# A change to a kernel

A Trainium2 kernel in raw Bass. Each change is traced through the code before it is run; then its result is given, and at the end why.

## The inputs

From the reference program:

~~~python
kernel_name = 'mk_conv_attn_hybrid_d2_conv_nhwc768_r4_8cf580'
~~~

The reference program's inputs, by name, type and shape:

~~~text
x: float32 [4, 16, 16, 192]
L0_conv_in_proj_w: float32 [192, 192]
L0_conv_conv_w: float32 [96, 1, 3, 3]
L0_conv_conv_b: float32 [96]
L0_conv_x_proj_w: float32 [4, 44, 96]
L0_conv_dt_projs_w: float32 [4, 96, 12]
L0_conv_dt_projs_b: float32 [4, 96]
L0_conv_A_logs: float32 [384, 16]
L0_conv_Ds: float32 [384]
L0_conv_out_norm_g: float32 [96]
L0_conv_out_norm_b: float32 [96]
L0_conv_out_proj_w: float32 [192, 96]
L1_attn_w_qkv: float32 [576, 192]
L1_attn_b_qkv: float32 [576]
L1_attn_w_proj: float32 [192, 192]
L1_attn_b_proj: float32 [192]
L1_attn_projection: float32 [64, 16]
L1_ffn_Wq: float32 [192, 192]
L1_ffn_bq: float32 [192]
L1_ffn_Wk: float32 [192, 192]
L1_ffn_bk: float32 [192]
L1_ffn_Wv: float32 [192, 192]
L1_ffn_bv: float32 [192]
L1_ffn_Wr: float32 [192, 12]
L1_ffn_br: float32 [12]
L1_ffn_Wo: float32 [192, 192]
L1_ffn_bo: float32 [192]
L1_ffn_ln_g: float32 [192]
L1_ffn_ln_b: float32 [192]
~~~

## The kernel

This version passes the check below. Parts that the changes do not touch are left out, as marked.

~~~python
from contextlib import ExitStack
import concourse.bass as bass
from concourse import mybir
F32 = mybir.dt.float32
BF16 = mybir.dt.bfloat16
ALU = mybir.AluOpType
ACT = mybir.ActivationFunctionType
AX_X = mybir.AxisListType.X
P = 128
IMAGES, SIDE, CH = 4, 16, 192
L = SIDE * SIDE
HALVES = 2
IMG = IMAGES // HALVES
TOK = IMG * L
TILES = TOK // P
CK = CH // 2
DI, NS, RANK, DIRS = 96, 16, 12, 4
GRP = P // NS
UNITS = DI // GRP
CHUNK = 32
CHUNKS = DI // CHUNK
PER_CHUNK = CHUNK // GRP
XROWS = RANK + 2 * NS
GN_SIZE = CH // 32
HEADS, HD, FEAT, TOPK = 12, 16, 64, 6
HPC = CK // HD
PAIRS = HEADS // 2
KERNEL_EPS = 0.001
PER_ROUND = TOPK // 2
RING = 3
SLOTS = 3
STATE_SLOTS = 4
Y_LAG = 3
SOFTPLUS_LINEAR = 40.0
SERIES_BELOW = 0.0025
LAG = 1
PRE_RAW, PRE_CLIP, PRE_EXP, PRE_SERIES, PRE_LN = -4, -3, -2, -1, -1
PRE_MAX, PRE_MAX_SERIES, PRE_INP = 0, 1, 2
PRE_HI, PRE_REST, PRE_MID, PRE_LO = (2, 3), (4, 5), (5, 6), (6, 6)
LOG_MAX = 82.0
CONST2 = 3 + 1 + HPC + TOPK
ONES = 9
BEHIND = (0, 0, 0, 6)
FIRST_STEP = 4
ADD_Y = 3
ACC_ROWS = IMG * (SIDE + 2) - 2
SCANS = HALVES * DIRS
SLOT_COUNT = SCANS * UNITS
FINAL_RING = 8
ATTN_STEPS = (["yT", "yn", "gT", "o", "tn", "tT", "q0", "q1", "q2", "kv00", "kv01", "kv10", "kv11", "cx", "at", "aT",
               "p", "un", "hT", "lg", "cr"])
HEAD_STEPS = ["s0", "t0", "s1", "w0", "t1", "w1"]
FFN_STEPS = ["wqk", "wv", "fq", "fk", "fv"] + HEAD_STEPS + ["fo", "rn"]
WEIGHT_STEPS = (["w_out", "w_pbd"] + [f"w_qk{i}{rc}{c}" for i in range(2) for rc in range(2) for c in range(2)]
                + ["w_v", "w_proj", "w_f0", "w_f1", "w_f2"])
PE_COST = {"q0": 2.4, "q1": 2.4, "q2": 2.4, "kv00": 2.3, "kv01": 2.3, "kv10": 2.3, "kv11": 2.3, "cx": 3, "at": 3.5, "wqk": 2,
           "wv": 2, "fq": 2.4, "fk": 1.6, "fv": 2, "o": 3, "p": 3, "lg": 4, "s0": 2.5, "s1": 2.5, "t0": 2.5, "t1": 2.5}
PE_COST_ELSE = 1.5
PE_ROOM = 4.0
FRONT_BESIDE = ((1, "xh"), (8, "conv0"), (16, "conv1"), (19, "silu"), (21, "z"))
WEIGHTS_FIRST = 14
UNITS_AFTER = {step: 1 for step in ("q0", "q1", "q2", "kv00", "kv01", "kv10", "wqk", "wv", "fq", "fk")}
UNITS_AFTER_ELSE = 2
NO_PRODUCT = {"yn", "tn", "un", "rn", "conv0", "conv1", "silu"}
def side_work():
    beside = [[] for _ in range(SLOT_COUNT)]
    for at, step in FRONT_BESIDE:
        beside[at].append((step, 1))
    for i, step in enumerate(WEIGHT_STEPS):
        beside[WEIGHTS_FIRST + 2 * i].append((step, 0))
    steps = ATTN_STEPS + FFN_STEPS
    done, ready = [0, 0], [DIRS * UNITS + FIRST_STEP, DIRS * UNITS + FIRST_STEP + 1]
    for u in range(DIRS * UNITS, SLOT_COUNT):
        held = 0.0
        for n in (0, 1):
            if ready[n] > u or done[n] >= (len(steps) if n == 0 else done[0]):
                continue
            step = steps[done[n]]
            if step in HEAD_STEPS and n % IMG:
                continue
            if held and held + PE_COST.get(step, PE_COST_ELSE) > PE_ROOM:
                continue
            held += PE_COST.get(step, PE_COST_ELSE)
            beside[u].append((step, n))
            done[n] += 1
            ready[n] = u + UNITS_AFTER.get(step, UNITS_AFTER_ELSE)
    at = {step: i for i, step in enumerate(steps)}
    done += [0, 0]
    rest = []
    while min(done) < len(steps):
        for n in range(IMAGES):
            if done[n] == len(steps) or (n and done[n - 1] < min(len(steps), done[n] + 1 + BEHIND[n])):
                continue
            if n >= IMG and (done[n] == at["tT"] and done[n - IMG] <= at["fv"] or done[n] == at["un"] and done[n - IMG] <= at["fo"]):
                continue
            rest.append((steps[done[n]], n))
            done[n] += 1
    return beside, rest
def products(step, n):
    if step in NO_PRODUCT:
        return []
    if step in WEIGHT_STEPS:
        return [step]
    if step in HEAD_STEPS:
        heads = range(int(step[1]), TOPK, 2)
        return {"s": [f"s{n}{j}" for j in heads], "t": [f"pt{n}{j}" for j in heads], "w": [f"pv{n}"] * (step == "w0")}[step[0]]
    return [f"{step}_{n}"]
def preparing(u, at):
    n = (u - at) // UNITS + 1
    if u == 0 and at < 0:
        return 1
    return n if (u - at) % UNITS == 0 and 1 <= n < SCANS and (at >= 0 or n > 1) else None
def ring_plan():
# ... lines 114 to 117 left out
            names.append(f"d{preparing(u, PRE_RAW)}")
        for item in beside[u]:
            names += products(*item)
    early = len(names)
    for item in rest:
        names += products(*item)
    plan, held = {}, [0] * FINAL_RING
    for i, name in enumerate(names):
        at = i % RING if i < early else (i - early) % FINAL_RING
        plan[name] = (i, at, held[at])
        held[at] += 1
    return plan
def hybrid_kernel(nc, x, in_proj_w, conv_w, conv_b, x_proj_w, dt_w, dt_b, A_logs, Ds, norm_g, norm_b, out_proj_w,
                  w_qkv, b_qkv, w_proj, b_proj, projection, Wq, bq, Wk, bk, Wv, bv, Wr, br, Wo, bo, ln_g, ln_b, out):
    ring = ring_plan()
    x_d = x.rearrange("b h w c -> (b h w) c").rearrange("(t p) c -> p t c", p=P)
    out_d = out.rearrange("b h w c -> (b h w) c").rearrange("(t p) c -> p t c", p=P)
    with ExitStack() as ctx:
        ctx.enter_context(nc.allow_non_contiguous_dma(reason="small parameter vectors"))
        def sb(name, shape, dt=F32):
            return ctx.enter_context(nc.sbuf_tensor(name, shape, dt))
        def shared(name, *tenants):
            def words(shape, dt):
                n = 1
                for d in shape[1:]:
                    n *= d
                return n * (2 if dt == BF16 else 4) // 4
# ... lines 145 to 159 left out
        def sem(name):
            return ctx.enter_context(nc.semaphore(name))
        step_bc = [ctx.enter_context(nc.psum_tensor(f"step_bc{i}", [P, TOK], F32)) for i in range(2)]
        inp_bc = [ctx.enter_context(nc.psum_tensor(f"inp_bc{i}", [P, TOK], F32)) for i in range(2)]
        y_acc = ctx.enter_context(nc.psum_tensor("y_acc", [P, TOK], F32))
        banks = [ctx.enter_context(nc.psum_tensor(f"ring{i}", [P, TOK], F32)) for i in range(RING)]
        banks += step_bc + inp_bc + [y_acc]
        def bank(name):
            return banks[ring[name][1]]
# ... lines 169 to 208 left out
        prob = [sb("prob0", [P, PER_ROUND, 2, L]), prob1]
        probT = [sb("probT0", [P, PER_ROUND, 2, L]), probT1]
        fq = [sb("fq0", [CK, 2, L])]
        fk = [sb(f"fk{i}", [CK, L]) for i in range(IMG)]
        fv = [sb(f"fv{i}", [P, 2, TOPK, 2 * HD]) for i in range(IMG)]
# ... lines 214 to 218 left out
        cT = [cT0, sb("cT1", [CK + 1, L])]
# ... lines 220 to 223 left out
        spl = sb("spl", [DI, TOK])
# ... lines 225 to 264 left out
        rank = sb("rank", [1, IMG, HEADS])
        val = sb("val", [1, IMG, 3, HEADS])
        msum = sb("msum", [1, IMG, HEADS])
        col = sb("col", [CK, 3, 2, IMG])
        hot = sb("hot", [CK, 2, 2, IMG, TOPK])
        nmax = [sb(f"nmax{i}", [P, PER_ROUND, 2]) for i in range(2)]
        psum_row = [sb(f"psum_row{i}", [P, PER_ROUND, 2]) for i in range(2)]
        prec = [sb(f"prec{i}", [P, PER_ROUND, 2]) for i in range(2)]
        gn_banks = [step_bc[0], step_bc[1], inp_bc[0], inp_bc[1]]
        S = {n: sem("s_" + n) for n in (
            "w_in w_xp w_alog w_small w_gb w_qkv w_proj w_ffn w_wo w_bo zeroed const const2 ones ident filled repl small neg_a "
            "gn_turned gn_stats gn_dev gn_var gn_eps gn_rsqrt gn_bias xn padded z_kept gate_e gate_s conv conv_e xs0 xs "
            "a_exp raw b_there c_there sp_t sp_s sp_l sp_max sp_in sp_exp sp_ln step hi rest mid lo stack bc_step bc_inp decay drive state outp y_mm y_ev y_part "
            "stat_y agg_y eps_y rsqrt_y norm_y gate stat_t agg_t eps_t rsqrt_t norm_t ctx_lo a_rec att "
            "stat_u agg_u eps_u rsqrt_u norm_u router_in logit_eq rank slot_of vals val_rows hot sel "
            "stat_r agg_r eps_r rsqrt_r norm_r wsel_zero fin"
        ).split()}
        S["outd"] = [sem(f"s_outd{b}") for b in range(IMG)]
        S["x"] = [sem(f"s_x{h}") for h in range(HALVES)]
        for n in ("key", "prob_max", "prob", "prob_rec", "prob_divided", "weighed"):
            S[n] = [sem(f"s_{n}{i}") for i in range(2)]
        free = [sem(f"s_free{i}") for i in range(FINAL_RING)]
        beside, rest = side_work()
        def fetched(eng, name):
            eng.wait_ge(S["filled"], ring[name][0] + 1)
        def reuse(eng, name):
            _, at, held = ring[name]
            if held:
                eng.wait_ge(free[at], held)
        def taken(eng, name):
            eng.wait_ge(freed(name), ring[name][2] + 1)
        def freed(name):
            return free[ring[name][1]]
        def round_of(n, j):
            return n // IMG * 2 + j % 2, j // 2, n // IMG * TOPK + j % 2 * PER_ROUND + j // 2
        def round_before(n, j):
            return (n, j - 1) if j % 2 else (n - IMG, j + 1) if n >= IMG else None
        def key_count(n, step):
            return 4 * (n // IMG) + 2 * int(step[2]) + int(step[3]) + 1
# ... lines 304 to 334 left out
            def repeat(n, at, dst, gone, there):
                if n >= 2:
                    sp.wait_ge(S[gone], UNITS * (n - 1))
                for c in range(GRP):
                    sp.dma_start(dst[c * NS:(c + 1) * NS, n % 2, :], bc[at:at + NS, :]).then_inc(S[there], 16)
# ... lines 340 to 360 left out
        def _(pool):
# ... lines 362 to 390 left out
            def inv_sqrt(dst, src, ready, count, done):
                pool.wait_ge(S[ready], count)
                g.tensor_tensor(dst, src, neg_half[0:dst.shape[0], 0:dst.shape[1]], ALU.pow).then_inc(S[done], 1)
# ... lines 394 to 403 left out
            for i in range(HPC):
                g.affine_select(out=dmatch[:], in_=dmatch[:], pattern=[[-1, HD]], compare_op=ALU.not_equal,
                                fill=1.0, base=-HD * i, channel_multiplier=1).then_inc(S["const2"], 1)
                pool.wait_ge(S["const2"], 5 + i)
            for j in range(TOPK):
                g.memset(slot_no[:, j:j + 1], float(j)).then_inc(S["const2"], 1)
            def orders(h):
                pool.wait_ge(S["xs0"], IMG * (h + 1))
                grid = xs[:, h, 0, :].rearrange("p (b y x) -> p b x y", b=IMG, x=SIDE)
                rows = xs[:, h, 0, :].rearrange("p (b l) -> p b l", b=IMG)
                for b in range(IMG):
                    g.tensor_copy(xs[:, h, 1, b * L:(b + 1) * L].rearrange("p (x y) -> p x y", x=SIDE),
                                  grid[:, b, :, :]).then_inc(S["xs"], 1)
                g.tensor_copy(xs[:, h, 2, :].rearrange("p (b l) -> p b l", b=IMG), rows[:, :, ::-1]).then_inc(S["xs"], 1)
                for b in range(IMG):
                    g.tensor_copy(xs[:, h, 3, b * L:(b + 1) * L].rearrange("p (x y) -> p x y", x=SIDE),
                                  grid[:, b, ::-1, ::-1]).then_inc(S["xs"], 1)
            def series(n):
                pool.wait_ge(S["sp_exp"], n + 1)
                if n > 0:
                    pool.wait_ge(S["sp_max"], n)
                g.tensor_scalar(sps[:], spe[:], -0.5, 1.0, ALU.mult, ALU.add).then_inc(S["sp_t"], 1)
                pool.wait_ge(S["sp_t"], n + 1)
                g.tensor_tensor(sps[:], sps[:], spe[:], ALU.mult).then_inc(S["sp_s"], 1)
            def left_of_mid(n, i):
                pool.wait_ge(S["mid"], 2 * n + i + 1)
                g.tensor_tensor(lo[:, i, :], step2[:, i, :], mid[:, i, :], ALU.subtract).then_inc(S["lo"], 1)
            def weigh(u):
                n, g12 = u // UNITS, u % UNITS
                if g12 == 0:
                    pool.wait_ge(S["c_there"], 16 * GRP * (n + 1))
                pool.wait_ge(S["state"], u + 1)
                if u >= SLOTS:
                    pool.wait_ge(S["y_mm"], u - SLOTS + 1)
                g.tensor_tensor(outp[:, u % SLOTS, :], state[:, u % STATE_SLOTS, :], c_rep[:, n % 2, :],
                                ALU.mult).then_inc(S["outp"], 1)
            def divide_by_sum(n, j):
                p = n % IMG
                _, i, count = round_of(n, j)
                pool.wait_ge(S["prob_rec"][p], count + 1)
                for q in range(2):
                    g.tensor_scalar(prob[p][:, i, q, :], prob[p][:, i, q, :], prec[p][:, i, q:q + 1], None,
                                    ALU.mult).then_inc(S["prob_divided"][p], 1)
            def side(step, n):
                h, b = n // IMG, n % IMG
                ts = slice(2 * b, 2 * b + 2)
                if step == "silu":
                    orders(n)
                for at, (tag, where) in enumerate((("y", "yT"), ("t", "o"), ("u", "p"), ("r", "fo"))):
                    if step == where:
                        inv_sqrt(rs[:, at, ts], mv[:, at, ts, 1], "eps_" + tag, n + 1, "rsqrt_" + tag)
                if step == "yn":
                    pool.wait_ge(S["norm_y"], 3 * (n + 1))
                    g.tensor_tensor(yn[:, ts, :], yn[:, ts, :], z[:, h, ts, :], ALU.mult).then_inc(S["gate"], 1)
                if step in ("t0", "t1"):
                    for j in range(int(step[1]), TOPK, 2):
                        divide_by_sum(n, j)
                if step == "rn":
                    pool.wait_ge(S["norm_r"], 4 * (n + 1))
                    g.tensor_tensor(res[:, ts, :], res[:, ts, :], x_tok[:, 2 * n:2 * n + 2, :], ALU.add).then_inc(S["fin"], 1)
            series(0)
            left_of_mid(0, 0)
            left_of_mid(0, 1)
# ... lines 467 to 483 left out
        def _(act):
            a = nc.scalar
            def evac(name, *copies):
                fetched(act, name)
                for dst, src in copies:
                    ins = a.copy(dst, src)
                ins.then_inc(freed(name), 1)
            a.preload_act_table_set("natural_log_exp_and_others")
            evac("w_in", (inT[:].rearrange("p a b -> p (a b)"), bank("w_in")[0:CK, 0:2 * CH]))
# ... lines 493 to 499 left out
            def group_normed(h):
                for c in range(2):
                    for b in range(IMG):
                        s = c * IMAGES + h * IMG + b
                        a.activation(xnT[:, c, h * TOK + b * L:h * TOK + (b + 1) * L],
                                     gn_banks[2 * h + c][0:CK, b * L:(b + 1) * L],
                                     ACT.Identity, bias=gbi[:, s:s + 1], scale=grs[:, s:s + 1]).then_inc(S["xn"], 1)
            def front(step, h):
                if step == "xh":
                    if h:
                        act.wait_ge(S["conv"], 9 * h)
                    evac(f"xh_{h}", *[(xpad[:, b, 1:SIDE + 1, 1:SIDE + 1],
                                       bank(f"xh_{h}")[0:DI, b * L:(b + 1) * L].rearrange("p (y x) -> p y x", y=SIDE))
                                      for b in range(IMG)])
                if step == "z":
                    src = bank(f"z_{h}")[:, 0:TILES * DI].rearrange("p (t c) -> p t c", t=TILES)
                    fetched(act, f"z_{h}")
                    a.copy(z[:, h, :, :], src).then_inc(S["z_kept"], 1)
                    if h:
                        act.wait_ge(S["gate_s"], h)
                    a.activation(ze[:], src, ACT.Exp, scale=-1.0).then_inc(freed(f"z_{h}"), 1)
                    taken(act, f"z_{h}")
                    a.activation(ze[:], ze[:], ACT.Ln, bias=1.0).then_inc(S["gate_e"], 1)
                    act.wait_ge(S["gate_e"], 2 * h + 1)
                    a.activation(ze[:], ze[:], ACT.Exp, scale=-1.0).then_inc(S["gate_e"], 1)
                if step == "silu":
                    act.wait_ge(S["conv"], 9 * (h + 1))
                    if h:
                        act.wait_ge(S["xs0"], IMG * h)
                    for b in range(IMG):
                        a.activation(sg[:, b * L:(b + 1) * L], conv_out[b], ACT.Exp, scale=-1.0).then_inc(S["conv_e"], 1)
                    act.wait_ge(S["conv_e"], 4 * h + 2)
                    a.activation(sg[:], sg[:], ACT.Ln, bias=1.0).then_inc(S["conv_e"], 1)
                    act.wait_ge(S["conv_e"], 4 * h + 3)
                    a.activation(sg[:], sg[:], ACT.Exp, scale=-1.0).then_inc(S["conv_e"], 1)
# ... lines 535 to 554 left out
            def pre_raw(n):
                fetched(act, f"d{n}")
                if n > 0:
                    act.wait_ge(S["lo"], 2 * n)
                a.activation(step2[:, 0, :], bank(f"d{n}")[0:DI, :], ACT.Identity,
                             bias=dtb[:, n % DIRS:n % DIRS + 1]).then_inc(S["raw"], 1)
                if n > 0:
                    act.wait_ge(S["b_there"], 16 * GRP * n)
                    act.wait_ge(S["c_there"], 16 * GRP * n)
                a.copy(bc[DI:, :], bank(f"d{n}")[DI:, :]).then_inc(freed(f"d{n}"), 1)
            def pre_softplus(n):
                act.wait_ge(S["sp_in"], n + 1)
                if n > 0:
                    act.wait_ge(S["sp_s"], n)
                a.activation(spe[:], spl[:], ACT.Exp).then_inc(S["sp_exp"], 1)
                act.wait_ge(S["sp_exp"], n + 1)
                a.activation(spl[:], spe[:], ACT.Ln, bias=1.0).then_inc(S["sp_ln"], 1)
            def pre_hi(n, i):
                act.wait_ge(S["step"] if i else S["sp_max"], n + 1)
                if n > 0:
                    act.wait_ge(S["stack"], 16 * 9 * n)
                a.copy(hi[:, i, :], step2[:, i, :]).then_inc(S["hi"], 1)
            def pre_mid(n, i):
                act.wait_ge(S["rest"], 2 * n + i + 1)
                a.copy(mid[:, i, :], step2[:, i, :]).then_inc(S["mid"], 1)
            def expo(u):
                act.wait_ge(S["bc_step"], u + 1)
                if u >= SLOTS:
                    act.wait_ge(S["state"], u - SLOTS + 1)
                at = u % (DIRS * UNITS)
                a.activation(decay[:, u % SLOTS, :, 1:L],
                             step_bc[u % 2][:, :].rearrange("p (b l) -> p b l", b=IMG)[:, :, 1:L],
                             ACT.Exp, scale=a_neg[:, at:at + 1]).then_inc(S["decay"], 1)
            def turned_probs(n, j):
                p, i = n % IMG, j // 2
                if j % 2:
                    fetched(act, f"pv{n}")
                elif n >= IMG:
                    act.wait_ge(S["weighed"][p], n // IMG)
                name = f"pt{n}{j}"
                evac(name, (probT[p][:, i, :, :].rearrange("p a b -> p (a b)"), bank(name)[:, :]))
            def exp_scores(n, j):
                p = n % IMG
                _, i, count = round_of(n, j)
                name = f"s{n}{j}"
                act.wait_ge(S["prob_max"][p], count + 1)
                before = round_before(n, j)
                if before:
                    fetched(act, "pt%d%d" % before)
                for q in range(2):
                    a.activation(prob[p][:, i, q, :], bank(name)[:, q * L:(q + 1) * L], ACT.Exp,
                                 bias=nmax[p][:, i, q:q + 1],
                                 accum_out=psum_row[p][:, i, q:q + 1]).then_inc(S["prob"][p] if q == 0 else freed(name), 1)
            def side(step, n):
                h, b = n // IMG, n % IMG
                name = f"{step}_{n}"
                img = slice(b * L, (b + 1) * L)
                p = b
                if step in WEIGHT_STEPS:
# ... lines 614 to 622 left out
                elif step == "hT":
                    fetched(act, name)
                    for c in range(2):
                        a.activation(hT[0:CK, c, img], bank(name)[0:CK, c * L:(c + 1) * L], ACT.Copy,
                                     accum_out=rin[0:CK, c, b:b + 1]).then_inc(S["router_in"] if c == 0 else freed(name), 1)
                elif step[:2] == "kv":
                    t, j = 2 * b + int(step[2]), int(step[3])
                    fetched(act, name)
                    act.wait_ge(S["key"][b], key_count(n, step))
                    a.copy(v1[:, t, j * HPC:(j + 1) * HPC, 0:HD],
                           bank(name)[:, HPC * FEAT:HPC * FEAT + CK].rearrange("p (h d) -> p h d", d=HD)).then_inc(freed(name), 1)
                elif step == "cx":
                    fetched(act, name)
                    src = bank(name)[:, 0:PAIRS * 2 * (HD + 1)].rearrange("p (i d) -> p i d", i=PAIRS)
                    a.copy(cbd[0:FEAT, b, :, 0:HD + 1], src[0:FEAT, :, 0:HD + 1]).then_inc(S["ctx_lo"], 1)
                    a.copy(cbd[FEAT:P, b, :, HD + 1:], src[FEAT:P, :, HD + 1:]).then_inc(freed(name), 1)
                elif step == "wqk":
                    if h:
# ... lines 641 to 661 left out
                elif step == "fv":
                    act.wait_ge(S["ones"], ONES)
                    src = bank(name)[:, 0:2 * CK].rearrange("p (t i e d) -> p t i e d", t=2, e=2, d=HD)
                    dst = fv[p][:].rearrange("p t (i e) c -> p t i e c", e=2)
                    evac(name, *[(dst[:, t, :, e, e * HD:(e + 1) * HD], src[:, t, :, e, :]) for t in range(2) for e in range(2)])
                elif step in ("s0", "s1"):
                    for j in range(int(step[1]), TOPK, 2):
                        exp_scores(n, j)
                elif step in ("t0", "t1"):
                    for j in range(int(step[1]), TOPK, 2):
                        turned_probs(n, j)
            pre_raw(0)
            pre_softplus(0)
            front("z", 0)
            for i in range(2):
                pre_hi(0, i)
            for i in range(2):
                pre_mid(0, i)
            act.wait_ge(S["neg_a"], 1)
            act.wait_ge(S["ones"], ONES)
            for u in range(SLOT_COUNT):
                expo(u)
# ... lines 684 to 699 left out
        def _(dve):
            v = nc.vector
            v.memset(decay[:], 0.0).then_inc(S["ones"], 1)
            v.memset(tT[CK:CK + 1, :, :], 1.0).then_inc(S["ones"], 1)
            for i in range(IMG):
                v.memset(fv[i][:], 0.0).then_inc(S["ones"], 1)
                v.memset(cT[i][CK:CK + 1, :], 1.0).then_inc(S["ones"], 1)
            v.memset(v1[:, :, :, HD:HD + 1], 1.0).then_inc(S["ones"], 1)
            v.memset(cbd[:], 0.0).then_inc(S["ones"], 1)
            v.memset(rin[CK:CK + 1, :, :], float(L)).then_inc(S["ones"], 1)
            for i in range(4):
                h, c = i // 2, i % 2
                dve.wait_ge(S["gn_turned"], i + 1)
                for b in range(IMG):
                    v.bn_stats(gst[:, c * IMAGES + h * IMG + b, :], gn_banks[i][0:CK, b * L:(b + 1) * L]).then_inc(S["gn_stats"], 1)
# ... lines 715 to 717 left out
            fetched(dve, "w_alog")
            v.tensor_scalar(a_log[:], bank("w_alog")[:, 0:DIRS * UNITS], LOG_MAX, None, ALU.min).then_inc(freed("w_alog"), 1)
            fetched(dve, "gm")
            dve.wait_ge(S["gn_stats"], 16)
            v.tensor_copy(gmean[:], bank("gm")[0:CK, 0:8]).then_inc(freed("gm"), 1)
            taken(dve, "gm")
            v.tensor_tensor(gdv[:], gmv[:, :, 0], gmean[:], ALU.subtract).then_inc(S["gn_dev"], 1)
            dve.wait_ge(S["gn_dev"], 1)
            v.tensor_tensor(gsq[:], gdv[:], gdv[:], ALU.mult).then_inc(S["gn_dev"], 1)
            dve.wait_ge(S["gn_dev"], 2)
            v.tensor_tensor(gva[:], gsq[:], gmv[:, :, 1], ALU.add).then_inc(S["gn_var"], 1)
            fetched(dve, "gv")
            v.tensor_scalar(gve[:], bank("gv")[0:CK, 0:8], 1e-5, None, ALU.add).then_inc(freed("gv"), 1)
            taken(dve, "gv")
            v.tensor_scalar(gmean[:], gmean[:], -1.0, None, ALU.mult).then_inc(S["gn_eps"], 1)
            dve.wait_ge(S["gn_rsqrt"], 1)
            v.tensor_tensor(gbi[:], gmean[:], grs[:], ALU.mult).then_inc(S["gn_bias"], 1)
            dve.wait_ge(S["w_small"], 64)
            v.reduce_sum(dsum[:], dsk[:], AX_X).then_inc(S["small"], 1)
            def front(step, h):
                if step in ("conv0", "conv1"):
                    for i in (range(5) if step == "conv0" else range(5, 9)):
                        window = xpad[:].rearrange("p b y x -> p (b y) x")[:, i // 3:i // 3 + ACC_ROWS, i % 3:i % 3 + SIDE]
                        sums = acc[:]
                        if i == 0:
                            taken(dve, f"xh_{h}")
                            if h:
                                dve.wait_ge(S["xs0"], IMG * h)
                            v.tensor_scalar(sums, window, cw[:, 0:1], cb[:, 0:1], ALU.mult, ALU.add).then_inc(S["conv"], 1)
                        else:
                            dve.wait_ge(S["conv"], 9 * h + i)
                            v.scalar_tensor_tensor(sums, window, cw[:, i:i + 1], sums, ALU.mult, ALU.add).then_inc(S["conv"], 1)
                if step == "silu":
                    dve.wait_ge(S["conv"], 9 * (h + 1))
                    dve.wait_ge(S["conv_e"], 4 * (h + 1))
                    for b in range(IMG):
                        img = slice(b * L, (b + 1) * L)
                        v.tensor_tensor(xs[:, h, 0, img], conv_out[b], sg[:, img], ALU.mult).then_inc(S["xs0"], 1)
                    v.memset(wsel[h][:], 0.0).then_inc(S["wsel_zero"], 1)
                if step == "z":
                    dve.wait_ge(S["z_kept"], h + 1)
                    dve.wait_ge(S["gate_e"], 2 * (h + 1))
                    v.tensor_tensor(z[:, h, :, :], z[:, h, :, :], ze[:], ALU.mult).then_inc(S["gate_s"], 1)
            def weights(step):
                if step == "w_out":
                    dve.wait_ge(S["w_qkv"], 48)
                    dve.wait_ge(S["ident"], 1)
                    v.tensor_copy(prep[:], proj[:].unsqueeze(1).to_broadcast([FEAT, HPC, HD])).then_inc(S["repl"], 1)
                    v.tensor_copy(irep[:], ident[0:FEAT, 0:FEAT].unsqueeze(1).to_broadcast([FEAT, HPC, FEAT])).then_inc(S["repl"], 1)
                if step == "w_pbd":
                    fetched(dve, "w_pbd")
                    dve.wait_ge(S["const"], 8)
                    v.scalar_tensor_tensor(pbd[:], bank("w_pbd")[0:CK, 0:HPC * FEAT], float(HD) ** -0.25,
                                           pmask[:].rearrange("p a b -> p (a b)"), ALU.mult, ALU.mult).then_inc(freed("w_pbd"), 1)
# ... lines 772 to 776 left out
            def pre_clip(n):
                dve.wait_ge(S["raw"], n + 1)
                v.tensor_scalar(spl[:], step2[:, 0, :], SOFTPLUS_LINEAR, None, ALU.min).then_inc(S["sp_in"], 1)
            def pre_ln(n):
                dve.wait_ge(S["sp_ln"], n + 1)
                v.scalar_tensor_tensor(spl[:], spe[:], SERIES_BELOW, spl[:], ALU.is_ge, ALU.mult).then_inc(S["sp_l"], 1)
            def pre_max(n):
                dve.wait_ge(S["sp_l"], 2 * n + 1)
                v.tensor_tensor(step2[:, 0, :], step2[:, 0, :], spl[:], ALU.max).then_inc(S["sp_l"], 1)
            def pre_max_series(n):
                dve.wait_ge(S["sp_l"], 2 * n + 2)
                dve.wait_ge(S["sp_s"], n + 1)
                v.tensor_tensor(step2[:, 0, :], step2[:, 0, :], sps[:], ALU.max).then_inc(S["sp_max"], 1)
            def pre_inp(n):
                h, k = n // DIRS, n % DIRS
                dve.wait_ge(S["sp_max"], n + 1)
                if k > 0:
                    dve.wait_ge(S["xs"], 5 * (h + 1))
                v.tensor_tensor(step2[:, 1, :], step2[:, 0, :], xs[:, h, k, :], ALU.mult).then_inc(S["step"], 1)
            def left_of_hi(n, i):
                dve.wait_ge(S["hi"], 2 * n + i + 1)
                v.tensor_tensor(step2[:, i, :], step2[:, i, :], hi[:, i, :], ALU.subtract).then_inc(S["rest"], 1)
            def drive_of(u):
                n = u // UNITS
                if u % UNITS == 0:
                    dve.wait_ge(S["b_there"], 16 * GRP * (n + 1))
                dve.wait_ge(S["bc_inp"], u + 1)
                v.tensor_tensor(inp_bc[u % 2][:, :], b_rep[:, n % 2, :], inp_bc[u % 2][:, :],
                                ALU.mult).then_inc(S["drive"], 1)
            def scan(u):
                dve.wait_ge(S["drive"], u + 1)
                dve.wait_ge(S["decay"], u + 1)
                if u >= STATE_SLOTS:
                    dve.wait_ge(S["outp"], u - STATE_SLOTS + 1)
                v.tensor_tensor_scan(state[:, u % STATE_SLOTS, :], decay[:, u % SLOTS, :, :].rearrange("p b l -> p (b l)"),
                                     inp_bc[u % 2][:, :], 0.0, ALU.mult, ALU.add).then_inc(S["state"], 1)
# ... lines 813 to 834 left out
            def statistics(n, i, src_of, tag, eps):
                b = n % IMG
                for t in range(2):
                    v.bn_stats(mst[:, i, 2 * b + t, :], src_of(t)).then_inc(S["stat_" + tag], 1)
                dve.wait_ge(S["stat_" + tag], 2 * (n + 1))
                for t in range(2):
                    v.bn_aggr(mv[:, i, 2 * b + t, :], mst[:, i, 2 * b + t, :]).then_inc(S["agg_" + tag], 1)
                dve.wait_ge(S["agg_" + tag], 2 * (n + 1))
                v.tensor_scalar(mv[:, i, 2 * b:2 * b + 2, 1], mv[:, i, 2 * b:2 * b + 2, 1], eps, None, ALU.add).then_inc(S["eps_" + tag], 1)
            def normed(n, i, dst, src_of, tag):
                b = n % IMG
                dve.wait_ge(S["rsqrt_" + tag], n + 1)
                for t in range(2):
                    v.tensor_scalar(dst[:, 2 * b + t, :], src_of(t), mv[:, i, 2 * b + t, 0:1], rs[:, i, 2 * b + t:2 * b + t + 1],
                                    ALU.subtract, ALU.mult).then_inc(S["norm_" + tag], 1)
# ... lines 850 to 863 left out
            def residual(dst, src, name):
                fetched(dve, name)
                v.tensor_tensor(dst, src, bank(name)[:, 0:2 * CH].rearrange("p (t c) -> p t c", t=2), ALU.add).then_inc(freed(name), 1)
                taken(dve, name)
            def route(n):
# ... lines 869 to 871 left out
                lg_, val_, rank_, msum_ = lg[:, b, :], val[:, b, :, :], rank[:, b, :], msum[:, b, :]
                v.tensor_scalar(lg_, bank(name)[0:1, 0:HEADS], 1.0 / L, None, ALU.mult).then_inc(freed(name), 1)
                taken(dve, name)
                li = lg_.unsqueeze(2).to_broadcast([1, HEADS, HEADS])
# ... lines 876 to 878 left out
                dve.wait_ge(S["logit_eq"], n + 1)
                v.tensor_tensor(eq[:], eq[:], tri[:], ALU.mult).then_inc(S["rank"], 1)
                dve.wait_ge(S["rank"], 5 * n + 2)
                v.tensor_tensor(eq[:], gt[:], eq[:], ALU.add).then_inc(S["rank"], 1)
                dve.wait_ge(S["rank"], 5 * n + 3)
                v.reduce_sum(rank_, eq[:], AX_X).then_inc(S["rank"], 1)
                dve.wait_ge(S["rank"], 5 * n + 4)
                v.tensor_scalar(val_[:, 2, :], rank_, float(TOPK), None, ALU.is_lt).then_inc(S["rank"], 1)
                dve.wait_ge(S["rank"], 5 * n + 5)
                v.tensor_tensor(gt[:], tri[:], val_[:, 2, :].unsqueeze(1).to_broadcast([1, HEADS, HEADS]), ALU.mult).then_inc(S["slot_of"], 1)
                v.tensor_tensor(msum_, val_[:, 2, :], lg_, ALU.add).then_inc(S["slot_of"], 1)
                dve.wait_ge(S["slot_of"], 2 * (n + 1))
# ... lines 891 to 894 left out
            def row_max(n, j):
                p = n % IMG
                _, i, count = round_of(n, j)
                name = f"s{n}{j}"
                fetched(dve, name)
                before = round_before(n, j)
                if before:
                    taken(dve, "s%d%d" % before)
                v.tensor_reduce(nmax[p][:, i, :], bank(name)[:, :].rearrange("p (q k) -> p q k", q=2), AX_X, ALU.max,
                                negate=True).then_inc(S["prob_max"][p], 1)
            def invert_sum(n, j):
                p = n % IMG
                _, i, count = round_of(n, j)
                taken(dve, f"s{n}{j}")
                before = round_before(n, j)
                if before:
                    dve.wait_ge(S["prob_divided"][p], 2 * (round_of(*before)[2] + 1))
                v.reciprocal(prec[p][:, i, :], psum_row[p][:, i, :]).then_inc(S["prob_rec"][p], 1)
            def keep_heads(n):
                dve.wait_ge(S["weighed"][n % IMG], n // IMG + 1)
                v.tensor_copy(cT[n % IMG][0:CK, :], bank(f"pv{n}")[0:CK, 0:L]).then_inc(freed(f"pv{n}"), 1)
            def side(step, n):
                h, b = n // IMG, n % IMG
                p = b
                name = f"{step}_{n}"
                ts = slice(2 * b, 2 * b + 2)
                tk = x_tok[:, 2 * n:2 * n + 2, :]
# ... lines 922 to 936 left out
                elif step[0] == "q":
                    fetched(dve, name)
                    i = 2 * int(step[1])
                    v.tensor_scalar(qp[:, i:i + 2, b * L:(b + 1) * L], bank(name)[:, :].rearrange("p (i l) -> p i l", i=2),
                                    KERNEL_EPS, KERNEL_EPS, ALU.add, ALU.max).then_inc(freed(name), 1)
                elif step[:2] == "kv":
                    t, j, w = 2 * b + int(step[2]), int(step[3]), HPC * FEAT
                    fetched(dve, name)
                    v.tensor_scalar(kp[:, t, j * w:(j + 1) * w], bank(name)[:, 0:w], KERNEL_EPS, KERNEL_EPS,
                                    ALU.add, ALU.max).then_inc(S["key"][b], 1)
                elif step == "at":
                    fetched(dve, name)
# ... lines 949 to 951 left out
                    for t in range(2):
                        v.tensor_tensor(ao[:, 2 * b + t, :].rearrange("p (h d) -> p h d", d=HD), src[:, t, :, 0:HD],
                                        arec[:, 2 * b + t, :].unsqueeze(2).to_broadcast([P, HEADS, HD]),
                                        ALU.mult).then_inc(S["att"] if t == 0 else freed(name), 1)
                elif step == "p":
                    residual(tk, tk, name)
# ... lines 958 to 962 left out
                elif step == "cr":
                    fetched(dve, name)
                    if n >= IMG:
                        dve.wait_ge(S["hot"], 4 * (n - 1))
                    v.tensor_copy(col[:, :, :, b], bank(name)[0:CK, 0:6].rearrange("p (u i) -> p u i", u=3)).then_inc(freed(name), 1)
                    taken(dve, f"cr_{n}")
                    if n >= IMG:
                        dve.wait_ge(S["sel"], 4 * (n - 1))
                    for i in range(2):
                        for u, w in ((0, 1), (1, 2)):
                            v.tensor_scalar(hot[:, u, i, b, :], slot_no[:], col[:, 0, i, b:b + 1], col[:, w, i, b:b + 1],
                                            ALU.is_equal, ALU.mult).then_inc(S["hot"], 1)
                    dve.wait_ge(S["hot"], 4 * (n + 1))
                    if n >= IMG:
                        fetched(dve, f"wv_{n - IMG}")
                    for i in range(2):
                        v.tensor_tensor(sel_m[:, b, i, :, :], dmatch[:].unsqueeze(1).to_broadcast([CK, TOPK, HD]),
                                        hot[:, 0, i, b, :].unsqueeze(2).to_broadcast([CK, TOPK, HD]), ALU.mult).then_inc(S["sel"], 1)
                        v.tensor_tensor(sel_u[:, b, i, :, :], dmatch[:].unsqueeze(1).to_broadcast([CK, TOPK, HD]),
                                        hot[:, 1, i, b, :].unsqueeze(2).to_broadcast([CK, TOPK, HD]), ALU.mult).then_inc(S["sel"], 1)
                elif step in ("s0", "s1"):
                    for j in range(int(step[1]), TOPK, 2):
                        row_max(n, j)
                elif step in ("t0", "t1"):
                    for j in range(int(step[1]), TOPK, 2):
                        invert_sum(n, j)
                elif step == "w1":
                    keep_heads(n)
                elif step == "fo":
                    if h:
                        dve.wait_ge(S["outd"][b], 16 * h)
                    residual(res[:, ts, :], hn[:, ts, :], name)
# ... lines 995 to 1024 left out
        def _(pe):
            t_ = nc.tensor
            idn = ident[:]
            def begin(name):
                reuse(pe, name)
                return bank(name)
            def done(ins):
                ins.then_inc(S["filled"], 1)
# ... lines 1033 to 1071 left out
            def front(step, h):
                b_ = begin(f"{step}_{h}")
                pe.wait_ge(S["xn"], 4 * (h + 1))
                if step == "xh":
                    for c in range(2):
                        ins = t_.matmul(b_[0:DI, :], inT[:, c, 0:DI], xnT[:, c, h * TOK:(h + 1) * TOK], start=(c == 0), stop=(c == 1))
                else:
                    for t in range(TILES):
                        for c in range(2):
                            at = h * TOK + t * P
                            ins = t_.matmul(b_[:, t * DI:(t + 1) * DI], xnT[:, c, at:at + P], inT[:, c, DI:2 * DI],
                                            start=(c == 0), stop=(c == 1))
                done(ins)
# ... lines 1085 to 1113 left out
            def pre(n):
                h, k = n // DIRS, n % DIRS
                if k == 0:
                    pe.wait_ge(S["xs0"], IMG * (h + 1))
                else:
                    pe.wait_ge(S["xs"], 5 * (h + 1))
                b_ = begin(f"d{n}")
                done(t_.matmul(b_[:, :], pre_w[:, k, :], xs[:, h, k, :], start=True, stop=True))
# ... lines 1122 to 1134 left out
            def sum_states(u):
                n, g12 = u // UNITS, u % UNITS
                pe.wait_ge(S["outp"], u + 1)
                if g12 == 0 and n > 0:
                    pe.wait_ge(S["y_ev"], n)
                at = DI - GRP - GRP * g12
                t_.matmul(y_acc[0:DI, :], band[:, at:at + DI], outp[:, u % SLOTS, :],
                          start=(g12 == 0), stop=(g12 == UNITS - 1)).then_inc(S["y_mm"], 1)
            def scores(n, r):
                p = n % IMG
                heads = range(r, TOPK, 2)
                banks_ = [begin(f"s{n}{j}") for j in heads]
                for q in range(2):
                    for j, b_ in zip(heads, banks_):
                        rows = slice(2 * HD * (j // 2), 2 * HD * (j // 2 + 1))
                        ins = t_.matmul(b_[:, q * L:(q + 1) * L], fq[p][rows, r, q * P:(q + 1) * P], fk[p][rows, :],
                                        start=True, stop=True)
                        if q == 1:
                            done(ins)
            def turn_probs(n, r):
                p = n % IMG
                for j in range(r, TOPK, 2):
                    b_ = begin(f"pt{n}{j}")
                    pe.wait_ge(S["prob_divided"][p], 2 * (round_of(n, j)[2] + 1))
                    for kt in range(2):
                        for q in range(2):
                            ins = t_.transpose(b_[:, (2 * kt + q) * P:(2 * kt + q + 1) * P],
                                               prob[p][:, j // 2, q, kt * P:(kt + 1) * P], idn)
                    done(ins)
            def weigh_values(n, r):
                p = n % IMG
                b_ = begin(f"pv{n}") if r == 0 else bank(f"pv{n}")
                for j in range(r, TOPK, 2):
                    taken(pe, f"pt{n}{j}")
                for kt in range(2):
                    for j in range(r, TOPK, 2):
                        ins = t_.matmul(b_[2 * HD * (j // 2):2 * HD * (j // 2 + 1), 0:L], fv[p][:, kt, j, :],
                                        probT[p][:, j // 2, kt, :], start=(r == 0 and kt == 0), stop=(r == 1 and kt == 1))
                if r == 0:
                    done(ins)
                else:
                    ins.then_inc(S["weighed"][p], 1)
            def turn(b_, src, b):
                for c in range(2):
                    for t in range(2):
                        ins = t_.transpose(b_[0:CK, c * L + t * P:c * L + (t + 1) * P], src[:, 2 * b + t, c * CK:(c + 1) * CK], idn)
                done(ins)
# ... lines 1182 to 1334 left out
_INS = ["x"] + ["L0_conv_" + n for n in ("in_proj_w", "conv_w", "conv_b", "x_proj_w", "dt_projs_w", "dt_projs_b", "A_logs",
# ... lines 1336 to 1338 left out
_OUTS = [((4, 16, 16, 192), "float32")]
def kernel(**inputs):
# ... lines 1341 to 1346 left out
    for name in _INS:
        a = _np.ascontiguousarray(inputs[name])
        arrays[f"in_{name}_dram"] = a
        args.append(nc.dram_tensor(f"in_{name}_dram", a.shape, _mybir.dt.from_np(a.dtype), kind="ExternalInput").ap())
    for i, (shape, dtype) in enumerate(_OUTS):
        dt = _mybir.dt.from_np(_np.dtype(dtype))
        args.append(nc.dram_tensor(f"out_{i}_dram", shape, dt, kind="ExternalOutput").ap())
# ... lines 1354 to 1358 left out
~~~

## The check

Each version is built for the chip and then run in the instruction-level simulator with its race detector on. The run must end, and the outputs must be finite and agree with the reference within bounds. A version can fail by a data race, a semaphore race, a deadlock, NaN or inf, wrong values, a read of memory that it has not written, or a refusal by the build. The simulator fills memory that was never written with NaN and refuses most reads of bytes that still belong to an earlier tile. The race detector takes semaphore waits and drains, with what follows from them, as order. Queue order serves between TensorE's matmuls and transposes, except in the row-tile case below; on another engine it does not order a compute instruction's write after an earlier compute instruction's read, whatever the distance. It also counts as data races, when nothing orders them, two engines on one PSUM bank and 32-partition quadrant, reads included; two matmuls from different row tiles of one tiling mode into one bank and quadrant; and two Pool instructions in which different Q7 cores both read or both write the same 16 partitions, the cores being counted from each operand's start partition. A wait on an engine's compute instruction covers its earlier compute instructions. Most reads of SBUF or PSUM bytes last written under another tensor's name are refused, padding included.

## Change 1, to the kernel above

~~~diff
--- before.py
+++ after.py
@@ -39,7 +39,7 @@
 PRE_HI, PRE_REST, PRE_MID, PRE_LO = (2, 3), (4, 5), (5, 6), (6, 6)
 LOG_MAX = 82.0
 CONST2 = 3 + 1 + HPC + TOPK
-ONES = 9
+ONES = 13
 BEHIND = (0, 0, 0, 6)
 FIRST_STEP = 4
 ADD_Y = 3
@@ -76,7 +76,7 @@
             if ready[n] > u or done[n] >= (len(steps) if n == 0 else done[0]):
                 continue
             step = steps[done[n]]
-            if step in HEAD_STEPS and n % IMG:
+            if step in HEAD_STEPS and (n % IMG or step == "w0"):
                 continue
             if held and held + PE_COST.get(step, PE_COST_ELSE) > PE_ROOM:
                 continue
@@ -103,7 +103,7 @@
         return [step]
     if step in HEAD_STEPS:
         heads = range(int(step[1]), TOPK, 2)
-        return {"s": [f"s{n}{j}" for j in heads], "t": [f"pt{n}{j}" for j in heads], "w": [f"pv{n}"] * (step == "w0")}[step[0]]
+        return {"s": [f"s{n}{j}" for j in heads], "t": [f"pt{n}{j}" for j in heads], "w": [f"pv{n}", f"pd{n}"] * (step == "w0")}[step[0]]
     return [f"{step}_{n}"]
 def preparing(u, at):
     n = (u - at) // UNITS + 1
@@ -121,9 +121,13 @@
     early = len(names)
     for item in rest:
         names += products(*item)
-    plan, held = {}, [0] * FINAL_RING
+    plan, held, turn = {}, [0] * FINAL_RING, 0
     for i, name in enumerate(names):
-        at = i % RING if i < early else (i - early) % FINAL_RING
+        if name[:2] in ("pv", "pd"):
+            at = FINAL_RING - 2 + (name[1] == "d")
+        else:
+            at = turn % (RING if i < early else FINAL_RING - 2)
+            turn = turn + 1 if i + 1 != early else 0
         plan[name] = (i, at, held[at])
         held[at] += 1
     return plan
@@ -268,8 +272,8 @@
         col = sb("col", [CK, 3, 2, IMG])
         hot = sb("hot", [CK, 2, 2, IMG, TOPK])
         nmax = [sb(f"nmax{i}", [P, PER_ROUND, 2]) for i in range(2)]
-        psum_row = [sb(f"psum_row{i}", [P, PER_ROUND, 2]) for i in range(2)]
-        prec = [sb(f"prec{i}", [P, PER_ROUND, 2]) for i in range(2)]
+        inv_den = [spl[0:CK, i * L:(i + 1) * L] for i in range(2)]
+        one_of = sb("one_of", [P, 2, 2, HD])
         gn_banks = [step_bc[0], step_bc[1], inp_bc[0], inp_bc[1]]
         S = {n: sem("s_" + n) for n in (
             "w_in w_xp w_alog w_small w_gb w_qkv w_proj w_ffn w_wo w_bo zeroed const const2 ones ident filled repl small neg_a "
@@ -281,7 +285,7 @@
         ).split()}
         S["outd"] = [sem(f"s_outd{b}") for b in range(IMG)]
         S["x"] = [sem(f"s_x{h}") for h in range(HALVES)]
-        for n in ("key", "prob_max", "prob", "prob_rec", "prob_divided", "weighed"):
+        for n in ("key", "prob_max", "prob", "weighed", "den"):
             S[n] = [sem(f"s_{n}{i}") for i in range(2)]
         free = [sem(f"s_free{i}") for i in range(FINAL_RING)]
         beside, rest = side_work()
@@ -437,13 +441,6 @@
                     pool.wait_ge(S["y_mm"], u - SLOTS + 1)
                 g.tensor_tensor(outp[:, u % SLOTS, :], state[:, u % STATE_SLOTS, :], c_rep[:, n % 2, :],
                                 ALU.mult).then_inc(S["outp"], 1)
-            def divide_by_sum(n, j):
-                p = n % IMG
-                _, i, count = round_of(n, j)
-                pool.wait_ge(S["prob_rec"][p], count + 1)
-                for q in range(2):
-                    g.tensor_scalar(prob[p][:, i, q, :], prob[p][:, i, q, :], prec[p][:, i, q:q + 1], None,
-                                    ALU.mult).then_inc(S["prob_divided"][p], 1)
             def side(step, n):
                 h, b = n // IMG, n % IMG
                 ts = slice(2 * b, 2 * b + 2)
@@ -455,9 +452,6 @@
                 if step == "yn":
                     pool.wait_ge(S["norm_y"], 3 * (n + 1))
                     g.tensor_tensor(yn[:, ts, :], yn[:, ts, :], z[:, h, ts, :], ALU.mult).then_inc(S["gate"], 1)
-                if step in ("t0", "t1"):
-                    for j in range(int(step[1]), TOPK, 2):
-                        divide_by_sum(n, j)
                 if step == "rn":
                     pool.wait_ge(S["norm_r"], 4 * (n + 1))
                     g.tensor_tensor(res[:, ts, :], res[:, ts, :], x_tok[:, 2 * n:2 * n + 2, :], ALU.add).then_inc(S["fin"], 1)
@@ -603,8 +597,7 @@
                     fetched(act, "pt%d%d" % before)
                 for q in range(2):
                     a.activation(prob[p][:, i, q, :], bank(name)[:, q * L:(q + 1) * L], ACT.Exp,
-                                 bias=nmax[p][:, i, q:q + 1],
-                                 accum_out=psum_row[p][:, i, q:q + 1]).then_inc(S["prob"][p] if q == 0 else freed(name), 1)
+                                 bias=nmax[p][:, i, q:q + 1]).then_inc(S["prob"][p] if q == 0 else freed(name), 1)
             def side(step, n):
                 h, b = n // IMG, n % IMG
                 name = f"{step}_{n}"
@@ -670,6 +663,13 @@
                 elif step in ("t0", "t1"):
                     for j in range(int(step[1]), TOPK, 2):
                         turned_probs(n, j)
+                elif step == "w1":
+                    act.wait_ge(S["weighed"][p], h + 1)
+                    if h:
+                        act.wait_ge(freed(f"pv{n - IMG}"), ring[f"pv{n - IMG}"][2] + 1)
+                    a.activation(inv_den[p], bank(f"pd{n}")[0:CK, 0:L], ACT.Ln).then_inc(S["den"][p], 1)
+                    act.wait_ge(S["den"][p], 2 * h + 1)
+                    a.activation(inv_den[p], inv_den[p], ACT.Exp, scale=-1.0).then_inc(S["den"][p], 1)
             pre_raw(0)
             pre_softplus(0)
             front("z", 0)
@@ -705,6 +705,9 @@
                 v.memset(fv[i][:], 0.0).then_inc(S["ones"], 1)
                 v.memset(cT[i][CK:CK + 1, :], 1.0).then_inc(S["ones"], 1)
             v.memset(v1[:, :, :, HD:HD + 1], 1.0).then_inc(S["ones"], 1)
+            for e in range(2):
+                for d in range(2):
+                    v.memset(one_of[:, e, d, :], float(e == d)).then_inc(S["ones"], 1)
             v.memset(cbd[:], 0.0).then_inc(S["ones"], 1)
             v.memset(rin[CK:CK + 1, :, :], float(L)).then_inc(S["ones"], 1)
             for i in range(4):
@@ -902,17 +905,10 @@
                     taken(dve, "s%d%d" % before)
                 v.tensor_reduce(nmax[p][:, i, :], bank(name)[:, :].rearrange("p (q k) -> p q k", q=2), AX_X, ALU.max,
                                 negate=True).then_inc(S["prob_max"][p], 1)
-            def invert_sum(n, j):
+            def keep_heads(n):
                 p = n % IMG
-                _, i, count = round_of(n, j)
-                taken(dve, f"s{n}{j}")
-                before = round_before(n, j)
-                if before:
-                    dve.wait_ge(S["prob_divided"][p], 2 * (round_of(*before)[2] + 1))
-                v.reciprocal(prec[p][:, i, :], psum_row[p][:, i, :]).then_inc(S["prob_rec"][p], 1)
-            def keep_heads(n):
-                dve.wait_ge(S["weighed"][n % IMG], n // IMG + 1)
-                v.tensor_copy(cT[n % IMG][0:CK, :], bank(f"pv{n}")[0:CK, 0:L]).then_inc(freed(f"pv{n}"), 1)
+                dve.wait_ge(S["den"][p], 2 * (n // IMG + 1))
+                v.tensor_tensor(cT[p][0:CK, :], bank(f"pv{n}")[0:CK, 0:L], inv_den[p], ALU.mult).then_inc(freed(f"pv{n}"), 1)
             def side(step, n):
                 h, b = n // IMG, n % IMG
                 p = b
@@ -983,9 +979,6 @@
                 elif step in ("s0", "s1"):
                     for j in range(int(step[1]), TOPK, 2):
                         row_max(n, j)
-                elif step in ("t0", "t1"):
-                    for j in range(int(step[1]), TOPK, 2):
-                        invert_sum(n, j)
                 elif step == "w1":
                     keep_heads(n)
                 elif step == "fo":
@@ -1155,7 +1148,7 @@
                 p = n % IMG
                 for j in range(r, TOPK, 2):
                     b_ = begin(f"pt{n}{j}")
-                    pe.wait_ge(S["prob_divided"][p], 2 * (round_of(n, j)[2] + 1))
+                    taken(pe, f"s{n}{j}")
                     for kt in range(2):
                         for q in range(2):
                             ins = t_.transpose(b_[:, (2 * kt + q) * P:(2 * kt + q + 1) * P],
@@ -1163,16 +1156,22 @@
                     done(ins)
             def weigh_values(n, r):
                 p = n % IMG
-                b_ = begin(f"pv{n}") if r == 0 else bank(f"pv{n}")
-                for j in range(r, TOPK, 2):
+                if r == 0:
+                    begin(f"pv{n}")
+                    begin(f"pd{n}")
+                heads = range(r, TOPK, 2)
+                for j in heads:
                     taken(pe, f"pt{n}{j}")
                 for kt in range(2):
-                    for j in range(r, TOPK, 2):
-                        ins = t_.matmul(b_[2 * HD * (j // 2):2 * HD * (j // 2 + 1), 0:L], fv[p][:, kt, j, :],
-                                        probT[p][:, j // 2, kt, :], start=(r == 0 and kt == 0), stop=(r == 1 and kt == 1))
-                if r == 0:
-                    done(ins)
-                else:
+                    for dst in ("pv", "pd"):
+                        for j in heads:
+                            at = 2 * HD * (j // 2)
+                            held = fv[p][:, kt, j, :] if dst == "pv" else one_of[:, r, :, :].rearrange("p e d -> p (e d)")
+                            ins = t_.matmul(bank(f"{dst}{n}")[at:at + 2 * HD, 0:L], held, probT[p][:, j // 2, kt, :],
+                                            start=(r == 0 and kt == 0), stop=(r == 1 and kt == 1))
+                        if r == 0 and kt == 1:
+                            done(ins)
+                if r == 1:
                     ins.then_inc(S["weighed"][p], 1)
             def turn(b_, src, b):
                 for c in range(2):
~~~

### Trace

1. The diff, hunk by hunk.
   - `ONES` goes from 9 to 13.
   - `side_work` keeps `w0` out of `beside`.
   - `products` gives `w0` two names, `pv{n}` and `pd{n}`.
   - `ring_plan` puts pv in bank 6 (`inp_bc[1]`) and pd in bank 7 (`y_acc`). The rest of the final work rotates over banks 0 to 5.
   - `psum_row` and `prec` go. `inv_den` is a view of `spl`, and `one_of` [128,2,2,16] is new.
   - Semaphores `prob`-rec and divided go, and `den` comes.
   - Pool loses `divide_by_sum`.
   - The Exp loses `accum_out`.
   - ACT gains a `w1` branch (Ln, then Exp).
   - DVE gains four memsets, loses `invert_sum`, and multiplies in `keep_heads`.
   - PE's `turn_probs` waits on `taken(pe, s..)`. `weigh_values` fills both pv and pd.

2. `ONES`. The old memsets are decay 1, tT 1, fv 2, cT 2, v1 1, cbd 1, rin 1, total 9. The `one_of` loops add 4, giving 13. PE reads `one_of` only after `taken(pe, pt..)`, an ACT increment that follows `act.wait_ge(S["ones"], ONES)`. Its bytes are therefore written and ordered.

3. Schedule of `w0`. Image 0 starts at u=52. Its steps before `s0` take 36 units for ATTN and 6 for wqk to fv, so `s0` falls at u=94 and `t0` would be ready at 96. `w0` never reached `beside` even before, so this hunk changes nothing there.

4. Can one bank for every pv deadlock through PE order? Image 1's `w0` needs bank 6 freed by image 0's `w1`, so image 0's `w1` has to come earlier on PE.
   - Image 1 in `beside`: yT 53, yn 55, gT 57, o 59, tn 61, tT 63. `q0` is held off by the 4.0 room until 71, then q1 73, q2 75, kv00 76, kv01 77, kv10 79, kv11 80, cx 83, at 85, aT 87, p 93, un 95.
   - It ends with done=18 against image 0's 27, a lag of 9. `w0` is index 29 and `w1` is 31, so a lag of 2 is enough.
   - Image 2 starts `rest` at 0, behind image 1's 18. Image 3 reaches `w0` only when `done[2]` is 34. Item order alone makes no cycle.

5. Ring rotation. Early names keep `turn % 3`. At `i + 1 == early` turn becomes 0, so the first final name takes bank 0. `scores` begins three names, which are three distinct banks of six. `held` still counts each bank's tenants.

6. Fill counts. In `weigh_values(n, 0)` with kt=1, the pv loop ends with `done`, then the pd loop with `done`. That matches the plan order pv, pd. The pd matmuls still read `probT` after pv's increment. ACT's overwrite by odd `turned_probs` also waits `fetched` on `pt{n}{j}`, whose index follows pd, and the Trainium skill (TensorE page) says MATMULs complete in program order. That read is covered.

7. First use of banks 6 and 7. `begin` waits for nothing when held is 0. PE's order before `rest` is in left-out lines. In the first round of `rest` stands `yT_2`, which needs half 1's finished y, and pv0 comes only in the third round. The printed lines show no fault, and the rest is not visible.

8. Values. `fv` places head j=2i+e in columns e*HD. `one_of[:, r]` is ones for d==r and zero otherwise, so r=0 gives sums on rows at..at+15 and r=1 adds them on at+16..at+31. `start` occurs once per quadrant (0, 32, 64) at r=0, kt=0. Pv and pd have separate banks, so neither group clears the other's bits. Weighed values times exp(-ln(sum)) equals the old normalised form, and each row sum is at least 1 because the maximum is subtracted.

9. ACT and DVE in `w1`. ACT waits `weighed >= h+1`, reads pd, sets `den` to 2h+1, waits for it, then brings it to 2h+2. DVE waits 2(h+1). For h=1 ACT also waits for pv of n-2 to be freed before overwriting `inv_den`. `spl` is last used by the eighth softplus, whose results the last scans depend on. The operands are PSUM plus SBUF on DVE, which is legal, and both SBUF sides start at partition 0.

10. Removed waits. The transposes used to wait on `prob_divided`; now `taken(pe, s{n}{j})` follows both Exps, because q=1 increments `freed`. Overwriting `prob` for the next round still waits `fetched` on the earlier `pt`. `nmax` keeps `taken` of the earlier s.

11. Who frees bank 7? In `rest` the plan gives pd0 (at 7, held 0), pd1 (7, 1), pd2 (7, 2), pd3 (7, 3). PE runs `begin(f"pd{n}")`, hence `reuse`: `if held: eng.wait_ge(free[at], held)`.
    - For pd0 there is no wait.
    - For pd1 it is `free[7] >= 1`.
    - The only reader of pd is `a.activation(inv_den[p], bank(f"pd{n}")...Ln).then_inc(S["den"][p], 1)`.
    - The following Exp also increments `den`.
    - `keep_heads` increments `freed(f"pv{n}")`, which is `free[6]`.
    - No printed line increments `freed(f"pd{n}")`.

12. Could another name raise `free[7]`? Under the new plan the rotation takes `turn % 3` or `turn % 6`, so only pd names map to 7. Unchanged left-out code releases through `freed(name)` for its own names and cannot name pd, which is new. `free[7]` therefore stays at 0.

13. Consequence, by hand. Image 0 passes `w0`, `t1`, `w1`: pv0 is freed and `free[6]` becomes 1. PE reaches image 1's `w0`, where `begin("pv1")` passes and `begin("pd1")` waits for `free[7] >= 1` for ever. PE never issues image 1's weighing. ACT and DVE then stop at `weighed[1]` and `den[1]`, and the run cannot end. This happens on every schedule.

14. Weighing. Image 0's accesses before that point are ordered by `weighed`, `den` and `filled`, and no race or unwritten read was found there. The certain fault is the missing release of pd's bank, first met at image 1's `w0`. The forecast is a hang.

Verdict before the run: it deadlocks (chance of passing: 3 in 100).

### Result

The version deadlocked.

~~~text
DeadlockException: Deadlock detected!
simulate(): machine quiescent with 25 timeline(s) still parked — deadlock:
  core 0 I-1550: parked on SemWait { wait: SyncWait { sync_type: semaphore, id: 115, ant_name: Some("s_filled"), wait_mode: sem_ge_imm, wait_value: Some(119), wait_reg: None }, receive_overhead_ns: 4 }
  core 0 I-2900: parked on SemWait { wait: SyncWait { sync_type: semaphore, id: 115, ant_name: Some("s_filled"), wait_mode: sem_ge_imm, wait_value: Some(119), wait_reg: None }, receive_overhead_ns: 7 }
  core 0 I-336: parked on SemWait { wait: SyncWait { sync_type: semaphore, id: 194, ant_name: Some("s_fin"), wait_mode: sem_ge_imm, wait_value: Some(2), wait_reg: None }, receive_overhead_ns: 0 }
[cut]
~~~

## Trying a fix

Steps 11 to 13 found it. The `s_filled` waits for 119 are fills that PE never reaches, parked in `begin("pd1")`; `s_fin` at 2 is likely image 1's output. The Ln must release pd's bank, since it is pd's only reader.

~~~diff
--- before.py
+++ after.py
@@ -668,6 +668,6 @@
                     if h:
                         act.wait_ge(freed(f"pv{n - IMG}"), ring[f"pv{n - IMG}"][2] + 1)
-                    a.activation(inv_den[p], bank(f"pd{n}")[0:CK, 0:L], ACT.Ln).then_inc(S["den"][p], 1)
-                    act.wait_ge(S["den"][p], 2 * h + 1)
+                    a.activation(inv_den[p], bank(f"pd{n}")[0:CK, 0:L], ACT.Ln).then_inc(freed(f"pd{n}"), 1)
+                    taken(act, f"pd{n}")
                     a.activation(inv_den[p], inv_den[p], ACT.Exp, scale=-1.0).then_inc(S["den"][p], 1)
             pre_raw(0)
@@ -908,5 +908,5 @@
             def keep_heads(n):
                 p = n % IMG
-                dve.wait_ge(S["den"][p], 2 * (n // IMG + 1))
+                dve.wait_ge(S["den"][p], n // IMG + 1)
                 v.tensor_tensor(cT[p][0:CK, :], bank(f"pv{n}")[0:CK, 0:L], inv_den[p], ALU.mult).then_inc(freed(f"pv{n}"), 1)
             def side(step, n):
~~~

Each Ln now raises `free[7]` once, so the counts 1, 2 and 3 that pd1, pd2 and pd3 need arrive. `taken` orders the Exp after the Ln. `den` rises once per image, matching DVE's `n // IMG + 1`. Each image's `w1` precedes the next image's `w0` in item order. The remaining risk is a fault in images 1 to 3 that the hang hid, such as a left-out handover of `y_acc`; the printed orders show none. Chance of passing: 88 in 100.

The patched version passed the check.

The pass confirms that bank 7's missing release was the fault and that `y_acc` brought no second one in the check; it was not run on a chip. The patch cures the fault: the Ln, pd's only printed reader, now gives the bank back when it completes. It gives up nothing of the change. Reading `s_fin` at 2 as image 1's output rests on left-out lines. Among the products whose readers are printed, no other lacks a release; some releases, such as those of `gT` and `aT`, lie in left-out lines.

## Why change 1 failed

The ring's own rule decides the case: `reuse` waits for as many releases of a bank as it has had earlier tenants, so for each tenant that another one follows, its last reader, or an instruction ordered after that reader, must raise that bank's `free` semaphore. Before the change the row sums lay in `psum_row`, in SBUF, and held no bank, while `pv` was freed by `keep_heads`. A chip would hang too (not run): the Trainium skill's page on debugging hangs lists unsatisfiable semaphore waits as a cause.

The trace in hindsight. The forecast was right. Step 11 decided it, by asking who increments `free[7]`; steps 12 and 13 carried it to image 1's `w0`. One detail in step 13 is false: "ACT and DVE then stop at `weighed[1]` and `den[1]`". Before image 1's `w1` both meet `fetched` for `kv10_2`, which PE never fills. Recounted and sound: 13 memsets, `s0` at u=94, `done` of 27 and 18, lag 9, six rotating banks. Step 12 rested on an inference about left-out lines, which the result supports. Step 7 left the first use of banks 6 and 7 open; the patched version keeps that plan, and its pass settles it for the check.

To carry over. When a change adds a product to a ring whose later tenants wait for a release, name the instruction that increments that slot's free semaphore for the new product, and check that its count reaches the second tenant's wait.
